# A change to a kernel

A Trainium2 kernel in raw Bass. Each change is traced through the code before it is run; then its result is given, and at the end why.

## The inputs

From the reference program:

~~~python
kernel_name = 'mk_flamingo_gated_d1_seqx_r4_26d503'
~~~

The reference program's inputs, by name, type and shape:

~~~text
x: float32 [4, 512, 512]
ctx_1024: float32 [4, 512, 256]
g_xattn: float32 [1]
g_ffn: float32 [1]
L0_xattn_in_proj_w: float32 [512, 256]
L0_xattn_conv_w: float32 [512, 4]
L0_xattn_conv_b: float32 [512]
L0_xattn_x_proj_w: float32 [48, 512]
L0_xattn_dt_proj_w: float32 [512, 16]
L0_xattn_dt_proj_b: float32 [512]
L0_xattn_A_log: float32 [512, 16]
L0_xattn_D: float32 [512]
L0_ffn_gate_weight: float32 [64, 512]
L0_ffn_inv_mapping: int32 [8, 8]
L0_ffn_mask_up_W: float32 [8, 512, 8]
L0_ffn_gate_W: float32 [8, 352, 512]
L0_ffn_gate_qa: float32 [8, 8, 8, 512]
L0_ffn_gate_qb: float32 [8, 8, 352, 8]
L0_ffn_gate_scale: float32 [8, 352]
L0_ffn_up_W: float32 [8, 352, 512]
L0_ffn_up_qa: float32 [8, 8, 8, 512]
L0_ffn_up_qb: float32 [8, 8, 352, 8]
L0_ffn_up_scale: float32 [8, 352]
L0_ffn_down_W: float32 [8, 512, 352]
L0_ffn_down_qa: float32 [8, 8, 8, 352]
L0_ffn_down_qb: float32 [8, 8, 512, 8]
L0_ffn_down_scale: float32 [8, 512]
L0_ffn_sh_gate_W: float32 [704, 512]
L0_ffn_sh_up_W: float32 [704, 512]
L0_ffn_sh_down_W: float32 [512, 704]
~~~

## The kernel

This version passes the check below. Parts that the changes do not touch are left out, as marked.

~~~python
from contextlib import ExitStack
import concourse.bass as bass
from concourse import mybir
F32 = mybir.dt.float32
F32R = mybir.dt.float32r
I32 = mybir.dt.int32
ALU = mybir.AluOpType
ACT = mybir.ActivationFunctionType
AX_X = mybir.AxisListType.X
P = 128
B, L, H = 4, 512, 512
HC = H // P
LC = L // P
DM = 256
NS, DR, TAPS = 16, 16, 4
NF, NK, NR = 8, 8, 8
# ... lines 17 to 19 left out
I = 352
IC = 3
# ... lines 22 to 24 left out
HALF = P // 2
GU = 2 * HC * I
D_W, D_QA, D_QB, D_S = 0, IC * H, IC * H + IC * P, IC * H + IC * P + H
D_SPLIT, D_ALL = D_S, D_S + H
PRE_IN, PRE_XP, PRE_DT, PRE_ALL = 0, 2 * H, 3 * H, 4 * H
# ... lines 30 to 32 left out
C_ID, C_MA, C_MB, C_E, C_AL, C_CW, C_CB, C_DB, C_D, C_GW, C_GX, C_GF, C_IO, C_ALL = (
    0, 128, 129, 130, 162, 226, 242, 246, 250, 254, 510, 511, 512, 513)
def gated_ssm_moe(nc, x, ctxT, gu, dd, pre, rr, cst, inv, out):
    with ExitStack() as ctx:
        def sb(name, shape, dt=F32):
            return ctx.enter_context(nc.sbuf_tensor(name, shape, dt))
        def sem(name):
            return ctx.enter_context(nc.semaphore(name))
        raw_gu = sb("raw_gu", [P, GU])
        raw_d = sb("raw_d", [P, D_ALL])
        raw_r = sb("raw_r", [P, R_ALL])
        gu_h, gu_l = sb("gu_h", [P, 2, HC, I], F32R), sb("gu_l", [P, 2, HC, I], F32R)
        d_h, d_l = sb("d_h", [P, D_SPLIT], F32R), sb("d_l", [P, D_SPLIT], F32R)
# ... lines 46 to 53 left out
        cwh, cbh = sb("cwh", [P, HC * TAPS]), sb("cbh", [P, HC])
# ... lines 55 to 58 left out
        xnT = sb("xnT", [P, HC, L])
        xe_h, xe_l = sb("xe_h", [P, HC, L], F32R), sb("xe_l", [P, HC, L], F32R)
        xt = sb("xt", [P, 2, L])
        wr_n, wr_c = sb("wr_next", [P, L]), sb("wr_cur", [P, L])
        rnd = sb("rnd", [P, L], F32R)
        ws = sb("ws", [P, L], F32R)
        soft_s = sb("soft_s", [P, L], F32R)
        aw = sb("aw", [P, L])
        aw_h, aw_l = sb("aw_h", [P, L], F32R), sb("aw_l", [P, L], F32R)
        daw_s = sb("daw_s", [P, L], F32R)
        tt = sb("tt", [P, 2, L])
        hh, hl = sb("hh", [P, IC, L], F32R), sb("hl", [P, IC, L], F32R)
        delta, du = sb("delta", [P, HC, L]), sb("du", [P, HC, L])
        yx = sb("yx", [P, HC, L + TAPS - 1])
        y = yx[:, :, TAPS - 1:]
# ... lines 74 to 90 left out
        wdT = aw[0:NE, :]
# ... lines 92 to 98 left out
        four = [b_g0, b_u0, b_g1, b_u1]
        ident = cs[:, C_ID:C_ID + P]
        dma_cst, dma_gu, dma_d, dma_r, dma_x, dma_ctx = (
            sem(n) for n in ("dma_cst", "dma_gu", "dma_d", "dma_r", "dma_x", "dma_ctx"))
        dma_out = sem("dma_out")
        set_dve, set_act = (
            sem(n) for n in ("set_dve", "set_act"))
        pool_scale_d, act_hi_d, dve_lo_d, pool_scale_r, act_hi_r, pool_lo_r = (
            sem(n) for n in ("pool_scale_d", "act_hi_d", "dve_lo_d", "pool_scale_r", "act_hi_r", "pool_lo_r"))
        act_hi_gu, pool_lo_g, pool_lo_u, act_mu, act_rsel = (
            sem(n) for n in ("act_hi_gu", "pool_lo_g", "pool_lo_u", "act_mu", "act_rsel"))
        dve_mu = sem("dve_mu")
        pe_qa, pe_gu, pe_wr, pe_xe, pe_dqa, pe_dn = (
            sem(n) for n in ("pe_qa", "pe_gu", "pe_wr", "pe_xe", "pe_dqa", "pe_dn"))
        pe_rep, act_ws, dve_ws, act_wrc, dve_xt, act_xe = (
            sem(n) for n in ("pe_rep", "act_ws", "dve_ws", "act_wrc", "dve_xt", "act_xe"))
        dve_xe, dve_aw, act_aw, dve_awl, act_daw, dve_daw = (
            sem(n) for n in ("dve_xe", "dve_aw", "act_aw", "dve_awl", "act_daw", "dve_daw"))
        act_tanh, dve_g2, dve_h, act_hh, dve_hl, dve_dn = (
            sem(n) for n in ("act_tanh", "dve_g2", "dve_h", "act_hh", "dve_hl", "dve_dn"))
        act_y = sem("act_y")
# ... lines 120 to 129 stand in the diff
            sem(n) for n in ("dve_s", "pe_dt", "act_abs", "act_relu", "act_ev", "dve_w"))
        act_ln, dve_y = (
            sem(n) for n in ("act_ln", "dve_y"))
        dve_stat, act_sqrt, dve_zh, act_tz, dve_z, dve_y3 = (
            sem(n) for n in ("dve_stat", "act_sqrt", "dve_zh", "act_tz", "dve_z", "dve_y3"))
        pe_yt, dve_x1, act_x1 = (
            sem(n) for n in ("pe_yt", "dve_x1", "act_x1"))
        dve_xn, pe_xnT, act_xnT, pe_lg = (
            sem(n) for n in ("dve_xn", "pe_xnT", "act_xnT", "pe_lg"))
        dve_rt, act_ex, pe_wdT, act_wdT, pe_fl, dve_ft = (
            sem(n) for n in ("dve_rt", "act_ex", "pe_wdT", "act_wdT", "pe_fl", "dve_ft"))
        act_fe, pe_sT, act_sr, act_sT, dve_sT = (
            sem(n) for n in ("act_fe", "pe_sT", "act_sr", "act_sT", "dve_sT"))
        def a_(b, e):
            return NX * b + e
        def r_(b, e):
            return NF * b + e
        def x_(b, e):
            return (NF + 1) * b + e
        def d_loaded(b, e):
            return 11 * b + 2 + e + (0 if isinstance(b, int) and b == B - 1 else 1)
        def pre_loaded(nb):
            return 1 if isinstance(nb, int) and nb == 0 else 11 * (nb - 1) + 2
# ... lines 153 to 161 left out
        ctx_h, ctx_l = [aw_h, daw_s], [aw_l, ws]
# ... lines 163 to 173 left out
        def _(sp):
            def load_gu(e):
                sp.dma_start(raw_gu[:], gu[e] if isinstance(e, int) else gu[bass.ds(e, 1)]
                             .rearrange("a p n -> (a p) n")).then_inc(dma_gu, 16)
            def load_d(e):
                sp.dma_start(raw_d[:], dd[e] if isinstance(e, int) else dd[bass.ds(e, 1)]
                             .rearrange("a p n -> (a p) n")).then_inc(dma_d, 16)
            def load_r(e):
                sp.dma_start(raw_r[:], rr[e] if isinstance(e, int) else rr[bass.ds(e, 1)]
                             .rearrange("a p n -> (a p) n")).then_inc(dma_r, 16)
            def load_pre():
                sp.dma_start(raw_d[:, 0:PRE_ALL], pre).then_inc(dma_d, 16)
            def of_batch(t, b):
                return t[b] if isinstance(b, int) else t[bass.ds(b, 1)].rearrange("a p n -> (a p) n")
            def load_x(b):
                src = x[b] if isinstance(b, int) else x[bass.ds(b, 1)].rearrange("a l h -> (a l) h")
                sp.dma_start(xu[:], src.rearrange("(c p) h -> p c h", p=P)).then_inc(dma_x, 16)
            def load_ctx(b):
# ... lines 192 to 198 stand in the diff
                    elif after == "experts":
                        load_d(0)
# ... lines 201 to 207 stand in the diff
                load_x(nb)
            def next_r(b, e, to):
                sp.wait_ge(pool_lo_r, r_(b, e) + 2)
                sp.wait_ge(dve_mu, r_(b, e) + 2)
                sp.wait_ge(act_rsel, r_(b, e) + 2)
                load_r(to)
            def next_gu(b, e, to):
                sp.wait_ge(pool_lo_u, a_(b, e) + 2)
                load_gu(to)
            sp.dma_start(cs[:], cst).then_inc(dma_cst, 16)
            sp.dma_start(inv_i[:], inv.partition_broadcast(NE)).then_inc(dma_cst, 16)
            sp.dma_start(dA[:], ctxT[0]).then_inc(dma_ctx, 16)
# ... lines 220 to 226 stand in the diff
            load_x(0)
            sp.wait_ge(pool_lo_r, 1)
            sp.wait_ge(dve_mu, 1)
            sp.wait_ge(act_rsel, 1)
            load_r(1)
            sp.wait_ge(pool_lo_u, 1)
# ... lines 233 to 235 left out
            def batch(b, after):
                last = after is None
                with sp.Fori(0, NF - 2) as e:
# ... lines 239 to 241 left out
                for e in range(NF - 2, NX):
# ... lines 243 to 249 left out
                    elif not last:
                        next_gu(b, e, e + 2 - NX)
                sp.wait_ge(dve_dn, LC * NX * (b + 1) + 1)
                dst = out[b] if isinstance(b, int) else out[bass.ds(b, 1)].rearrange("a l h -> (a l) h")
                sp.dma_start(dst.rearrange("(c p) h -> p c h", p=P), x1[:]).then_inc(dma_out, 16)
                if after == "pre":
                    first_d_and_x(b + 2)
            with sp.Fori(0, B - 2) as b:
# ... lines 258 to 260 left out
            sp.wait_ge(dma_out, 16 * (B + 1))
        @block.tensor
        def _(pe):
            mm = nc.tensor.matmul
            def replicate(nb, e, k):
                pe.wait_ge(dve_sel, ssm_rep(nb, e, k) + 1)
                pe.wait_ge(act_rep, ssm_rep(nb, e, k) + 1)
                mm(b_s[:], sel[:, k, :], s_st[:], start=True, stop=True).then_inc(pe_rep, 1)
            def in_proj(nb):
                pe.wait_ge(pool_ctx, 2 * (nb + 1))
                pe.wait_ge(dve_lo_in, nb + 1)
# ... lines 272 to 276 left out
                for m in range(HC):
                    n = 0
                    for c in range(DM // P):
                        o = PRE_IN + c * H + m * P
                        for w, v in three(d_h[:, o:o + P], d_l[:, o:o + P], ctx_h[c][:], ctx_l[c][:]):
                            i = mm(four[m][:], w, v, start=(n == 0), stop=(n == 5))
# ... lines 283 to 289 stand in the diff
                    o = PRE_XP + c * P
                    for w, v in three(d_h[:, o:o + P], d_l[:, o:o + P], u_h[c], u_l[c]):
                        i = mm(b_s[:], w, v, start=(n == 0), stop=(n == 11))
                        n += 1
                i.then_inc(pe_xd, 1)
                pe.wait_ge(dve_s, nb + 1)
                for m in range(HC):
                    o = PRE_DT + m * P
                    mm(b_dt[m][:], d_h[:, o:o + P], s_st[:], start=True, stop=False)
                    mm(b_dt[m][:], d_l[0:DR, o:o + P], s_st[0:DR, :], start=False, stop=True).then_inc(pe_dt, 1)
# ... lines 300 to 308 left out
            def xn_transposed(b, hcs):
                pe.wait_ge(dve_xn, LC * (b + 1))
                for hc in hcs:
                    if hc >= 2:
                        pe.wait_ge(act_xnT, HC * b + hc - 1)
                    for tc in range(LC):
                        i = nc.tensor.transpose(bt[hc % 2][:, tc * P:(tc + 1) * P],
                                                delta[:, tc, hc * P:(hc + 1) * P], ident)
                    i.then_inc(pe_xnT, 1)
            def logits(b):
                pe.wait_ge(act_xnT, HC * (b + 1))
                for tc in range(LC):
                    for c in range(HC):
                        i = mm(b_q[:, tc * NE:(tc + 1) * NE], xnT[:, c, tc * P:(tc + 1) * P], gw[:, c, :],
# ... lines 323 to 353 left out
            def body(b, e, last, routed, nxt, ssm, start=False):
                a, r = a_(b, e), (r_(b, e) if routed else None)
                xi = x_(b, e if routed else NF)
                if routed:
                    pe.wait_ge(pool_lo_r, r + 1)
                    n = 0
                    for c in range(HC):
                        pe.wait_ge(dve_xe, HC * xi + c + 1)
                        o = R_QA + c * P
                        for w, v in three(r_h[:, o:o + P], r_l[:, o:o + P], xe_h[:, c, :], xe_l[:, c, :]):
# ... lines 364 to 366 left out
                else:
                    pe.wait_ge(dve_xe, HC * xi + HC)
                for m in range(IC):
# ... lines 370 to 373 left out
                    for j, out_b in ((0, bg[m]), (1, bu[m])):
# ... lines 375 to 377 left out
                        for c in range(HC):
                            cols = slice(m * P, m * P + IW[m])
                            for w, v in three(gu_h[:, j, c, cols], gu_l[:, j, c, cols], xe_h[:, c, :], xe_l[:, c, :]):
                                i = mm(out_b[0:IW[m], :], w, v, start=(n == 0), stop=(n == 11 and not routed))
                                n += 1
                    if m < 2 and ssm:
                        replicate(b + 1, e, 2 + m)
                    if routed:
                        if m == 0:
                            pe.wait_ge(dve_awl, r + 1)
                        cols = slice(R_QB + m * P, R_QB + m * P + IW[m])
                        for k, (w, v) in enumerate(((r_h, aw_h), (r_h, aw_l), (r_l, aw_h))):
                            for j, out_b in ((0, bg[m]), (1, bu[m])):
                                rows = slice(j * HALF, (j + 1) * HALF)
                                i = mm(out_b[0:IW[m], :], w[rows, cols], v[rows, :], start=False, stop=(k == 2))
                    i.then_inc(pe_gu, 1)
                    if m == 1:
                        if nxt:
# ... lines 396 to 400 left out
                elif start:
                    y_transposed(b + 1, (0, 1))
                if nxt:
                    delta_xe(r + 1, LC * a + 1, (dve_h, IC * a + 2))
                def adapter_a(m):
                    pe.wait_ge(dve_hl, IC * a + m + 1)
                    k = slice(0, IW[m])
                    o = D_QA + m * P
                    n = 3 * m
                    for w, v in three(d_h[k, o:o + P], d_l[k, o:o + P], hh[k, m, :], hl[k, m, :]):
# ... lines 411 to 414 left out
                def down(tc, ms=range(IC)):
                    t = slice(tc * P, (tc + 1) * P)
                    for m in ms:
                        n = 3 * m
                        k = slice(0, IW[m])
                        o = D_W + m * H
                        for v, w in ((hh, d_h), (hl, d_h), (hh, d_l)):
                            i = mm(bd[tc][:], v[k, m, t], w[k, o:o + H], start=(n == 0),
                                   stop=(n == 8 and not routed))
                            n += 1
                        if m == IC - 1 and not routed:
                            i.then_inc(pe_dn, 1)
                def adapter_b(tc):
                    t = slice(tc * P, (tc + 1) * P)
# ... lines 429 to 435 stand in the diff
                    if nxt:
                        pe.wait_ge(dve_xt, HC * (r + 1) + 1)
                    down(0, range(IC - 1))
                    adapter_a(IC - 1)
                    down(0, [IC - 1])
# ... lines 441 to 455 stand in the diff
                    down(1, range(IC - 1))
                    if start and e == NX - 1:
                        logits(b + 1)
                    pe.wait_ge(dve_hl, IC * a + IC)
                    down(0, [IC - 1])
                    down(1, [IC - 1])
                    if start and e == NX - 2:
                        y_transposed(b + 1, (2, 3))
                    down(2)
                    down(3)
# ... lines 466 to 469 left out
            pe.wait_ge(act_d_u, HC)
            for dc in range(HC):
                mm(four[dc][:], ident, y[:, dc, :], start=True, stop=False, skip_group_check=True)
            replicate(0, 0, 0)
            replicate(0, 0, 1)
            def sum_states(e, stop):
# ... lines 476 to 485 stand in the diff
            with pe.Fori(0, NF - 1) as e:
                sum_states(e, False)
            sum_states(NF - 1, True)
            def bridge(b, pre):
# ... lines 490 to 493 left out
                if pre:
                    x_proj(b + 1)
                    replicate(b + 1, 0, 0)
                wrep(r_(b, 0))
                if pre:
                    replicate(b + 1, 0, 1)
                delta_xe(r_(b, 0), LC * a_(b, 0) + 1, (act_relu, HC * (b + 1) + 2) if pre else None)
                if pre:
                    pe.wait_ge(act_relu, HC * (b + 2))
            def batch(b, last, ssm):
                with pe.Fori(0, NF - 1) as e:
                    body(b, e, last, True, True, ssm)
                body(b, NF - 1, last, True, False, ssm)
# ... lines 507 to 519 left out
        def _(act):
            def f(out_, in_, func, **k):
                return nc.scalar.activation(out_, in_, func, **k)
            def rounded(out_, in_):
                return f(out_, in_, ACT.Copy)
            def split_d(loaded, routed, pe_ready, r=None):
                act.wait_ge(dma_d, 16 * loaded)
                if r is not None:
                    act.wait_ge(pool_scale_d, r + 1)
                for s_, v in pe_ready:
                    act.wait_ge(s_, v)
                n = D_SPLIT if routed else IC * H
                rounded(d_h[:, 0:n], raw_d[:, 0:n]).then_inc(act_hi_d, 1)
            def mu_conv(k, first):
# ... lines 534 to 537 left out
                rounded(rnd[:], raw).then_inc(act_mu, 1)
                act.wait_ge(act_mu, 2 * k + 1)
                f(raw, raw, ACT.Copy, scale=cs[:, C_MB:C_MB + 1]).then_inc(act_mu, 1)
                if not first:
                    act.wait_ge(pe_wr, k)
                rounded(r_sel[:], raw_r[:, R_SEL:R_SEL + P]).then_inc(act_rsel, 1)
            def split_r(k, a_done):
# ... lines 545 to 547 left out
                rounded(r_h[:], raw_r[:, 0:R_SPLIT]).then_inc(act_hi_r, 1)
            def split_gu(k, a_done):
# ... lines 550 to 552 left out
                for j in range(2):
                    rounded(gu_h[:, j], raw_gu[:, j * HC * I:(j + 1) * HC * I].rearrange("p (c i) -> p c i", c=HC)
                            ).then_inc(act_hi_gu, 1)
            def rep_copy(nb, e, k):
                act.wait_ge(pe_rep, ssm_rep(nb, e, k) + 1)
                n = 16 * nb + 2 * e + k // 2
                if k % 2 == 0:
                    act.wait_ge(pool_dbu, 4 * n + 4)
                    dst = b_rep[:, k // 2, :]
                else:
                    act.wait_ge(dve_p, 4 * n + 4)
                    dst = c_rep[:, k // 2, :]
                f(dst, b_s[:], ACT.Copy).then_inc(act_rep, 1)
            def exp_tile(nb, e, j):
# ... lines 567 to 571 left out
                f(dA[:, j % 2, :], delta[:, dc, :], ACT.Exp,
                  scale=col(a_neg, 2 * e + (dc * NS + k))).then_inc(act_da, 1)
            def wr_copy(r):
                act.wait_ge(pe_wr, r + 1)
                act.wait_ge(dve_mu, r + 1)
# ... lines 577 to 585 stand in the diff
                act.wait_ge(dma_ctx, 16 * (nb + 1))
                for c in range(DM // P):
                    rounded(ctx_h[c][:], dA[:, c, :]).then_inc(act_ctx, 1)
            def split_pre(nb):
                act.wait_ge(dma_d, 16 * pre_loaded(nb))
                if isinstance(nb, int):
                    if nb == 1:
                        act.wait_ge(pe_dt, HC)
# ... lines 594 to 609 stand in the diff
                    rounded(u_h[m], xu[:, m, :]).then_inc(act_u, 1)
            def x_proj(nb):
                act.wait_ge(pe_xd, nb + 1)
                rounded(rnd[HALF:P, :], b_s[HALF:P, :]).then_inc(act_rnd, 1)
                rounded(s_st[0:HALF, :], b_s[0:HALF, :]).then_inc(act_s, 1)
                for m in range(HC):
                    act.wait_ge(pe_dt, HC * nb + m + 1)
                    bias = cs[:, C_DB + m:C_DB + m + 1]
                    f(du[:, m, :], b_dt[m][:], ACT.Abs, bias=bias).then_inc(act_abs, 1)
                    f(delta[:, m, :], b_dt[m][:], ACT.Relu, bias=bias).then_inc(act_relu, 1)
                act.wait_ge(act_abs, HC * (nb + 1))
                f(du[:], du[:], ACT.Exp, scale=-1.0).then_inc(act_ev, 1)
            def softplus(nb):
# ... lines 623 to 625 left out
                for m in range(HC):
                    act.wait_ge(dve_w, 8 * nb + 4 + m // 2 + 1)
                    f(y[:, m, :], xu[:, m, :], ACT.Copy, scale=cs[:, C_D + m:C_D + m + 1]).then_inc(act_d_u, 1)
# ... lines 629 to 631 left out
            def tanh_z(b):
                act.wait_ge(dve_zh, LC * (b + 1))
                f(delta[:], xnT[:], ACT.Tanh).then_inc(act_tz, 1)
            def xnT_copy(b, hcs):
                for hc in hcs:
                    act.wait_ge(pe_xnT, HC * b + hc + 1)
                    f(xnT[:, hc, :], bt[hc % 2][:], ACT.Copy).then_inc(act_xnT, 1)
# ... lines 639 to 641 left out
            def bridge(b, pre):
# ... lines 643 to 651 left out
                rounded(rnd[HALF:P, :], b_s[HALF:P, :]).then_inc(act_sr, 1)
                rounded(soft_s[0:HALF, :], b_s[0:HALF, :]).then_inc(act_sT, 1)
# ... lines 654 to 656 left out
                if pre:
                    conv_tanh(b + 1)
                    x_proj(b + 1)
                    rep_copy(b + 1, 0, 0)
                wr_copy(r_(b, 0))
                if pre:
                    rep_copy(b + 1, 0, 1)
                xe_hi(b, 0, r_(b, 0))
                if pre:
                    softplus(b + 1)
            def body(b, e, last, routed, nxt, ssm, start=False, pre=False):
                a, r = a_(b, e), (r_(b, e) if routed else None)
                more_r = routed and not (last and not nxt)
                if routed:
                    act.wait_ge(act_ws, 3 * (r + 1))
                    f(wr_c[:], wr_n[:], ACT.Copy).then_inc(act_wrc, 1)
                if ssm:
# ... lines 674 to 676 left out
                if routed:
                    act.wait_ge(dve_aw, 2 * r + 1)
                    rounded(aw_h[:], aw[:]).then_inc(act_aw, 1)
                if ssm:
                    exp_tile(b + 1, e, 1)
                split_d(d_loaded(b, e), routed, [(pe_dn, LC * a + 1)], r)
                if ssm:
                    exp_tile(b + 1, e, 2)
                    rep_copy(b + 1, e, 2)
                if start:
                    root(2 * (b + 1) + e - NF)
                def tanh(m):
# ... lines 689 to 692 left out
                    f(tt[0:w, m % 2, :], bg[m][0:w, :], ACT.Tanh, scale=0.5).then_inc(act_tanh, 1)
                def h_hi(m):
                    w = IW[m]
                    act.wait_ge(dve_h, IC * a + m + 1)
                    rounded(hh[0:w, m, :], tt[0:w, m % 2, :]).then_inc(act_hh, 1)
# ... lines 698 to 701 left out
                elif start and pre:
                    round_ctx(b + 2)
                if ssm:
                    exp_tile(b + 1, e, 3)
                    rep_copy(b + 1, e, 3)
                tanh(1)
                if ssm:
                    exp_tile(b + 1, e, 4)
                h_hi(1)
                if ssm:
                    exp_tile(b + 1, e, 5)
                if nxt:
                    wr_copy(r + 1)
                if start and e == NX - 1:
                    xnT_copy(b + 1, (0, 1))
                tanh(2)
                h_hi(2)
# ... lines 719 to 735 stand in the diff
                    split_gu(a + 1, IC * (a + 1))
                if ssm:
                    exp_tile(b + 1, e, 7)
                    if nxt:
                        rep_copy(b + 1, e + 1, 0)
                        rep_copy(b + 1, e + 1, 1)
# ... lines 742 to 753 left out
            mu_conv(0, True)
            split_r(0, None)
            split_gu(0, None)
            rep_copy(0, 0, 0)
            rep_copy(0, 0, 1)
# ... lines 759 to 770 stand in the diff
            act.wait_ge(y_added, PRIME_Y + 64)
            for dc in range(HC):
                f(y[:, dc, :], four[dc][:], ACT.Copy).then_inc(act_y, 1)
            def batch(b, last, ssm, pre):
                with act.Fori(0, NF - 1) as e:
                    body(b, e, last, True, True, ssm)
                body(b, NF - 1, last, True, False, ssm)
# ... lines 778 to 793 left out
        def _(pool):
            v = nc.gpsimd
            def lo(out_, raw, hi):
                return v.tensor_tensor(out_, raw, hi.bitcast(F32), ALU.subtract)
            def scale_d(b, e):
                pool.wait_ge(dma_d, 16 * d_loaded(b, e))
                v.tensor_tensor(raw_d[:, D_QB:D_QB + H], raw_d[:, D_QB:D_QB + H], raw_d[:, D_S:D_S + H],
                                ALU.mult).then_inc(pool_scale_d, 1)
            def scale_r(k):
                pool.wait_ge(dma_r, 16 * (k + 1))
                v.tensor_tensor(raw_r[:, R_QB:R_QB + I], raw_r[:, R_QB:R_QB + I], raw_r[:, R_S:R_S + I],
                                ALU.mult).then_inc(pool_scale_r, 1)
            def split_r(k):
                pool.wait_ge(act_hi_r, k + 1)
                lo(r_l[:], raw_r[:, 0:R_SPLIT], r_h[:]).then_inc(pool_lo_r, 1)
            def split_gu(k):
                for j, s_ in enumerate((pool_lo_g, pool_lo_u)):
                    pool.wait_ge(act_hi_gu, 2 * k + j + 1)
                    lo(gu_l[:, j], raw_gu[:, j * HC * I:(j + 1) * HC * I].rearrange("p (c i) -> p c i", c=HC),
                       gu_h[:, j]).then_inc(s_, 1)
            def dbu(nb, e, j, ring):
                t = ssm_tile(nb, e, j)
                if j == 0:
                    pool.wait_ge(dve_y, nb + 1)
                if j % 4 == 0:
# ... lines 819 to 824 stand in the diff
                    lo(ctx_l[c][:], dA[:, c, :], ctx_h[c][:]).then_inc(pool_ctx, 1)
            def add_y(nb, e, j):
                if j == 0:
                    pool.wait_ge(act_d_u, HC * (nb + 1))
                pool.wait_ge(dve_p, ssm_tile(nb, e, j) + 9)
                yd = y[:, j % 4, :]
                v.tensor_tensor(yd, yd, ring[j % 2], ALU.add).then_inc(y_added, 1)
            def body(b, e, last, routed, nxt, ssm, start=False):
                a, r = a_(b, e), (r_(b, e) if routed else None)
                if routed:
                    scale_d(b, e)
                more_r = routed and not (last and not nxt)
                if more_r:
                    scale_r(r + 1)
                if ssm:
# ... lines 840 to 847 left out
                    split_gu(a + 1)
                if ssm:
                    add_y(b + 1, e, 6)
                    add_y(b + 1, e, 7)
# ... lines 852 to 857 stand in the diff
            with pool.Fori(0, NF) as e:
                for j in range(8):
                    dbu(0, e, j, ring_0)
            def batch(b, last, ssm, pre):
                with pool.Fori(0, NF - 1) as e:
                    body(b, e, last, True, True, ssm)
                body(b, NF - 1, last, True, False, ssm)
                body(b, NF, last, False, False, False)
                if pre:
# ... lines 867 to 874 stand in the diff
        def _(dve):
            v = nc.vector
            tt_ = v.tensor_tensor
            def stt(out_, a, s_, b_, op0, op1):
                return v.scalar_tensor_tensor(out=out_, in0=a, scalar=s_, in1=b_, op0=op0, op1=op1)
            def lo(out_, whole, hi):
                return tt_(out_, whole, hi.bitcast(F32), ALU.subtract)
# ... lines 882 to 891 left out
            def selectors(nb, e, ks):
                for k in ks:
                    v.tensor_scalar(sel[:, k, :], ones[:], col(cs, 2 * e + (C_E + (k % 2) * NS + k // 2)), None,
                                    ALU.mult).then_inc(dve_sel, 1)
            def tile(nb, e, j, ring):
# ... lines 897 to 900 left out
                v.tensor_tensor_scan(w, dA[:, j % 2, :], w, 0.0, ALU.mult, ALU.add).then_inc(dve_scan, 1)
# ... lines 902 to 904 left out
                tt_(w, w, c_rep[:, j // 4, :], ALU.mult).then_inc(dve_p, 1)
            def stats(u, src, half):
                step = chain(dve_stat, STAT_STEPS * u)
                step(carrier(0), False)
                for c in range(LC):
                    step(v.bn_stats(bst[:, c, :], src[:, c, :]), c == LC - 1)
# ... lines 911 to 913 left out
                step(v.tensor_scalar(st[:, 0, :], mv[:, :, 1], EPS, None, ALU.add))
                dve.wait_ge(act_sqrt, u + 1)
                step(v.reciprocal(st[:, 2, :], st[:, 1, :]))
                step(tt_(st[:, 3, :], st[:, 0, :], st[:, 2, :], ALU.mult))
                step(tt_(st[:, 4, :], st[:, 1, :], st[:, 3, :], ALU.add))
                step(v.reciprocal(st[:, 5, :], st[:, 4, :]))
                step(v.tensor_scalar(st[:, 6, :], st[:, 5, :], 1.0 if half else 2.0, None, ALU.mult))
                step(stt(st[:, 7, :], mv[:, :, 0], -1.0, st[:, 6, :], ALU.mult, ALU.mult))
            def normed(dst, src, c):
                return v.tensor_scalar(dst[:, c, :], src[:, c, :], st[:, 6, c:c + 1], st[:, 7, c:c + 1],
                                       ALU.mult, ALU.add)
# ... lines 925 to 948 stand in the diff
                for m in range(HC):
                    dve.wait_ge(act_tc, HC * nb + m + 1)
                    stt(xu[:, m, :], du[:, m, :], 1.0, delta[:, m, :], ALU.add, ALU.mult).then_inc(dve_u, 1)
                for m in range(HC):
                    dve.wait_ge(act_u, HC * nb + m + 1)
                    tt_(u_l[m], xu[:, m, :], u_h[m].bitcast(F32), ALU.subtract).then_inc(dve_ul, 1)
            def lo_state(nb):
                dve.wait_ge(act_rnd, nb + 1)
                dve.wait_ge(act_s, nb + 1)
                lo(s_st[HALF:P, :], b_s[HALF:P, :], rnd[HALF:P, :]).then_inc(dve_s, 1)
            def one_plus(nb):
                dve.wait_ge(act_ev, nb + 1)
                for q in range(2):
                    v.tensor_scalar(w_e[q][:], du[:, 2 * q:2 * q + 2, :], 1.0, None, ALU.add).then_inc(dve_w, 1)
            def softplus(nb):
                half = [slice(0, 2), slice(2, 4)]
                for q in range(2):
                    dve.wait_ge(act_ln, 2 * nb + q + 1)
                    stt(w_e[q][:], w_e[q][:], 1.0, du[:, half[q], :], ALU.subtract, ALU.subtract).then_inc(dve_w, 1)
# ... lines 968 to 971 left out
                for q in range(2):
                    dve.wait_ge(dve_w, 8 * nb + 4 + q + 1)
                    tt_(delta[:, half[q], :], delta[:, half[q], :], w_e[q][:], ALU.add).then_inc(dve_w, 1)
                dve.wait_ge(dve_w, 8 * nb + 8)
                tt_(du[:], delta[:], xu[:], ALU.mult).then_inc(dve_y, 1)
            def norm_z(b):
                for c in range(LC):
                    normed(xnT, xu, c).then_inc(dve_zh, 1)
            def y_gated(b):
                dve.wait_ge(act_tz, b + 1)
                stt(xnT[:], delta[:], 1.0, xnT[:], ALU.add, ALU.mult).then_inc(dve_z, 1)
# ... lines 983 to 985 left out
                tt_(du[:], y, xnT[:], ALU.mult).then_inc(dve_y3, 1)
            def add_ssm(b, lc):
                dve.wait_ge(pe_yt, LC * b + lc + 1)
                stt(xu[:, lc, :], bt[lc % 2][:], tgx[:], xu[:, lc, :], ALU.mult, ALU.add).then_inc(dve_x1, 1)
            def norm_x1(b):
                for c in range(LC):
                    normed(delta, xu, c).then_inc(dve_xn, 1)
            def route(b):
# ... lines 994 to 1000 left out
                step(v.tensor_reduce(mx[:], s_, AX_X, ALU.add))
                step(v.reciprocal(mx[:], mx[:]))
                step(tt_(s_, s_, mx[:].unsqueeze(2).broadcast_to([P, LC, NE]), ALU.mult))
# ... lines 1004 to 1011 left out
            def flat_weights(b):
# ... lines 1013 to 1017 left out
                step(v.tensor_scalar(fz, flat, 0.0, -1e9, ALU.is_equal, ALU.mult))
                step(tt_(fz, fz, flat, ALU.add))
# ... lines 1020 to 1022 left out
                step(v.tensor_reduce(g1[:], fz, AX_X, ALU.add))
                step(v.reciprocal(g1[:], g1[:]))
                step(v.tensor_reduce(g2[:], flat, AX_X, ALU.add))
                step(v.tensor_scalar(scal[:].rearrange("p c f -> p (c f)"), g2[:], tgf[:], None, ALU.mult))
                step(tt_(fz, fz, g1[:].unsqueeze(2).broadcast_to(bc), ALU.mult))
                step(v.tensor_copy(soft2, fv.rearrange("p (c n) -> p c n", c=LC).unsqueeze(2)
                                   .broadcast_to([P, LC, 2, NE])))
            def lo_soft(b):
                dve.wait_ge(act_sr, b + 1)
                dve.wait_ge(act_sT, b + 1)
                lo(soft_s[HALF:P, :], b_s[HALF:P, :], rnd[HALF:P, :]).then_inc(dve_sT, 1)
            def bridge(b, pre):
                if pre:
# ... lines 1036 to 1042 stand in the diff
                    u_parts(b + 1)
                    lo_state(b + 1)
                    selectors(b + 1, 0, (0, 1))
                    one_plus(b + 1)
                ws_lo(r_(b, 0))
                xe_sum(b, 0, r_(b, 0), 0)
                xe(b, 0, r_(b, 0))
# ... lines 1050 to 1052 left out
            def ws_lo(r):
                dve.wait_ge(act_ws, 3 * r + 3)
                lo(ws[HALF:P, :], b_q[HALF:P, :], rnd[HALF:P, :]).then_inc(dve_ws, 1)
            def split_d(split_count, routed):
                dve.wait_ge(act_hi_d, split_count)
                n = D_SPLIT if routed else IC * H
                lo(d_l[:, 0:n], raw_d[:, 0:n], d_h[:, 0:n]).then_inc(dve_lo_d, 1)
            def mask_up(k, first):
                dve.wait_ge(act_mu, 2 * k + 2)
                if not first:
                    dve.wait_ge(pe_xe, HC * k)
                stt(mu[:], rnd[:].bitcast(F32), cs[:, C_MA:C_MA + 1], raw_r[:, R_MU:R_MU + H], ALU.mult, ALU.add
                    ).then_inc(dve_mu, 1)
            def xe(b, e, r):
                for c in range(1, HC):
# ... lines 1068 to 1073 stand in the diff
                    dve.wait_ge(dve_xe, HC * x_(b, e) + c - 1)
                tt_(xt[:, c % 2, :], bx[c][:], xnT[:, c, :], ALU.add).then_inc(dve_xt, 1)
            def xe_lo(b, e, c):
                dve.wait_ge(act_xe, HC * x_(b, e) + c + 1)
                lo(xe_l[:, c, :], xt[:, c % 2, :], xe_h[:, c, :]).then_inc(dve_xe, 1)
            def body(b, e, last, routed, nxt, ssm, start=False):
                a, r = a_(b, e), (r_(b, e) if routed else None)
                if routed:
                    dve.wait_ge(pe_qa, r + 1)
                    dve.wait_ge(act_wrc, r + 1)
                    tt_(aw[:], b_q[:], wr_c[:], ALU.mult).then_inc(dve_aw, 1)
                    dve.wait_ge(act_aw, r + 1)
                    lo(aw_l[:], aw[:], aw_h[:]).then_inc(dve_awl, 1)
                if routed and not (last and not nxt):
                    mask_up(r + 1, False)
                def hidden(m):
# ... lines 1090 to 1092 left out
                    stt(t, t, 1.0, bg[m][0:w, :], ALU.add, ALU.mult).then_inc(dve_g2, 1)
                    dve.wait_ge(dve_g2, IC * a + m + 1)
                    stt(t, t, 0.5, bu[m][0:w, :], ALU.mult, ALU.mult).then_inc(dve_h, 1)
                    if m == IC - 1 and nxt:
                        xe_sum(b, e + 1, r + 1, 0)
# ... lines 1098 to 1100 left out
                    lo(hl[0:w, m, :], t, hh[0:w, m, :]).then_inc(dve_hl, 1)
                def tiles(*js):
                    if ssm:
                        for j in js:
                            tile(b + 1, e, j, ring)
                def add_down(tc):
                    dve.wait_ge(pe_dn, LC * a + tc + 2)
                    s_ = col(scal[:].rearrange("p c f -> p (c f)"), tc * NF + e) if routed else tgf[:]
                    stt(x1[:, tc, :], bd[tc][:], s_, x1[:, tc, :], ALU.mult, ALU.add).then_inc(dve_dn, 1)
# ... lines 1110 to 1112 left out
                elif start:
                    dve.wait_ge(dve_x1, LC * (b + 2))
                    stats(2 * (b + 1) + 1, xu, False)
                tiles(0)
                if ssm:
                    selectors(b + 1, e, (2, 3))
                    if nxt:
# ... lines 1120 to 1126 stand in the diff
                    norm_x1(b + 1)
                tiles(2, 3)
                hidden(1)
                if start and e == NF:
                    y_gated(b + 1)
                tiles(4)
                if nxt:
                    ws_lo(r + 1)
# ... lines 1135 to 1150 stand in the diff
                    route(b + 1)
                tiles(6)
                add_down(0)
                add_down(1)
                if start and e == NF:
# ... lines 1156 to 1171 left out
            v.tensor_scalar(cwh[:], cs[:, C_CW:C_CW + HC * TAPS], 0.5, None, ALU.mult).then_inc(set_dve, 1)
            v.tensor_scalar(cbh[:], cs[:, C_CB:C_CB + HC], 0.5, None, ALU.mult).then_inc(set_dve, 1)
            v.tensor_copy(inv_f[:], inv_i[:]).then_inc(set_dve, 1)
            dve.wait_ge(set_dve, 7)
            v.tensor_scalar(pm[:], inv_f[:], cs[0:NE, C_IO:C_IO + 1], None, ALU.is_equal).then_inc(set_dve, 1)
# ... lines 1177 to 1183 stand in the diff
            one_plus(0)
            softplus(0)
            mask_up(0, True)
            selectors(0, 0, (0, 1))
            def tiles_0(e, more):
                for j in range(8):
                    tile(0, e, j, ring_0)
                    if j == 0:
                        selectors(0, e, (2, 3))
                        if more:
# ... lines 1194 to 1197 left out
            def batch(b, last, ssm):
                with dve.Fori(0, NF - 1) as e:
                    body(b, e, last, True, True, ssm)
                body(b, NF - 1, last, True, False, ssm)
# ... lines 1202 to 1220 left out
def kernel(**inputs):
# ... lines 1222 to 1241 left out
    for f in range(NF):
# ... lines 1243 to 1249 left out
        qs = np.concatenate([np.broadcast_to(w[n][f], (HALF, I)) for n in ("gate_scale", "up_scale")])
        mup = np.repeat(w["mask_up_W"][f].T, NR, 0)
        p_, c_ = np.arange(P)[:, None] % HALF, np.arange(P)[None, :] % HALF
        selr = (p_ == f * NK + c_ // NR).astype(f32)
        rr.append(np.concatenate([chunks(qa.T), qb, qs, np.concatenate([mup, mup]), selr], 1))
    for s in range(2):
        rows = slice(s * I, (s + 1) * I)
# ... lines 1257 to 1260 left out
    xp[:, 0:DR + 2 * NS] = xp[:, HALF:HALF + DR + 2 * NS] = m["x_proj_w"].T
    dt = np.zeros((P, H), f32)
    dt[0:DR] = dt[HALF:HALF + DR] = m["dt_proj_w"].T
# ... lines 1264 to 1266 left out
    cst = np.concatenate([
        np.eye(P), 1 * (i % NR == 0) - 1 * ((i < HALF) & (i % NR == 1)), (i < HALF) & (i % NR == 1), i % HALF == DR + j,
# ... lines 1269 to 1283 left out
~~~

## The check

Each version is built for the chip and then run in the instruction-level simulator with its race detector on. The run must end, and the outputs must be finite and agree with the reference within bounds. A version can fail by a data race, a semaphore race, a deadlock, NaN or inf, wrong values, a read of memory that it has not written, or a refusal by the build. The simulator fills memory that was never written with NaN and refuses most reads of bytes that still belong to an earlier tile. The race detector takes semaphore waits and drains, with what follows from them, as order. Queue order serves between TensorE's matmuls and transposes, except in the row-tile case below; on another engine it does not order a compute instruction's write after an earlier compute instruction's read, whatever the distance. It also counts as data races, when nothing orders them, two engines on one PSUM bank and 32-partition quadrant, reads included; two matmuls from different row tiles of one tiling mode into one bank and quadrant; and two Pool instructions in which different Q7 cores both read or both write the same 16 partitions, the cores being counted from each operand's start partition. A wait on an engine's compute instruction covers its earlier compute instructions. Most reads of SBUF or PSUM bytes last written under another tensor's name are refused, padding included.

## Change 1, to the kernel above

~~~diff
--- before.py
+++ after.py
@@ -120,10 +120,11 @@
         dve_sel, act_rep, act_da, pool_dbu, dve_scan, dve_p = (
             sem(n) for n in ("dve_sel", "act_rep", "act_da", "pool_dbu", "dve_scan", "dve_p"))
         y_added = sem("y_added")
-        act_hi_in, dve_lo_in, act_d_u = (
-            sem(n) for n in ("act_hi_in", "dve_lo_in", "act_d_u"))
+        act_hi_in, dve_lo_in, act_hi_x, pool_lo_x, act_d_u = (
+            sem(n) for n in ("act_hi_in", "dve_lo_in", "act_hi_x", "pool_lo_x", "act_d_u"))
         act_ctx, pool_ctx, pe_in, act_xs, dve_cv, act_tc = (
             sem(n) for n in ("act_ctx", "pool_ctx", "pe_in", "act_xs", "dve_cv", "act_tc"))
+        act_cv = sem("act_cv")
         dve_u, act_u, dve_ul, pe_xd, act_rnd, act_s = (
             sem(n) for n in ("dve_u", "act_u", "dve_ul", "pe_xd", "act_rnd", "act_s"))
         dve_s, pe_dt, act_abs, act_relu, act_ev, dve_w = (
@@ -192,7 +193,7 @@
                 sp.wait_ge(dve_scan, PRIME + 64 * b)
                 sp.dma_start(dA[:], of_batch(ctxT, b)).then_inc(dma_ctx, 16)
             def next_d(b, e, after):
-                sp.wait_ge(dve_lo_d, d_loaded(b, e))
+                sp.wait_ge(dve_lo_d, a_(b, e) + 1)
                 if isinstance(e, int) and e == NX - 1:
                     if after == "pre":
                         load_pre()
@@ -201,7 +202,7 @@
                 else:
                     load_d(e + 1)
             def first_d_and_x(nb):
-                sp.wait_ge(dve_lo_d, pre_loaded(nb))
+                sp.wait_ge(pool_lo_x, nb + 1)
                 load_d(0)
                 sp.wait_ge(act_d_u, HC * (nb + 1))
                 sp.wait_ge(dve_y, nb + 1)
@@ -220,7 +221,8 @@
             load_pre()
             load_r(0)
             load_gu(0)
-            sp.wait_ge(dve_lo_d, 1)
+            sp.wait_ge(pool_lo_x, 1)
+            sp.wait_ge(dve_lo_in, 1)
             load_pre()
             sp.wait_ge(dve_y, 1)
             sp.wait_ge(act_d_u, HC)
@@ -283,7 +285,7 @@
                             n += 1
                     i.then_inc(pe_in, 1)
             def x_proj(nb):
-                pe.wait_ge(dve_lo_d, pre_loaded(nb))
+                pe.wait_ge(pool_lo_x, nb + 1)
                 n = 0
                 for c in range(HC):
                     pe.wait_ge(dve_ul, HC * nb + c + 1)
@@ -429,7 +431,7 @@
                     mm(bd[tc][:], daw_s[:, t], d_h[:, D_QB:D_QB + H], start=False, stop=False)
                     mm(bd[tc][:], daw_s[0:HALF, t], d_l[0:HALF, D_QB:D_QB + H],
                        start=False, stop=True).then_inc(pe_dn, 1)
-                pe.wait_ge(dve_lo_d, d_loaded(b, e))
+                pe.wait_ge(dve_lo_d, a_(b, e) + 1)
                 if routed:
                     adapter_a(0)
                     adapter_a(1)
@@ -441,15 +443,17 @@
                     if nxt:
                         pe.wait_ge(dve_xt, HC * (r + 1) + 2)
                     down(1)
+                    down(2)
+                    if nxt and ssm:
+                        replicate(b + 1, e + 1, 0)
                     pe.wait_ge(dve_daw, r + 2)
-                    pe.wait_ge(act_daw, r + 1)
-                    adapter_b(0)
-                    adapter_b(1)
-                    for tc in (2, 3):
-                        if nxt and ssm:
-                            replicate(b + 1, e + 1, tc - 2)
-                        down(tc)
+                    pe.wait_ge(act_daw, 2 * r + 2)
+                    for tc in range(3):
                         adapter_b(tc)
+                    if nxt and ssm:
+                        replicate(b + 1, e + 1, 1)
+                    down(3)
+                    adapter_b(3)
                 else:
                     pe.wait_ge(dve_hl, IC * a + IC - 1)
                     down(0, range(IC - 1))
@@ -476,10 +480,10 @@
                 for j in range(8):
                     if j == 0:
                         replicate(0, e, 2)
-                    elif j == 1:
                         replicate(0, e, 3)
-                    elif j in (4, 5) and not stop:
-                        replicate(0, e + 1, j - 4)
+                    elif j == 4 and not stop:
+                        replicate(0, e + 1, 0)
+                        replicate(0, e + 1, 1)
                     pe.wait_ge(dve_p, ssm_tile(0, e, j) + 9)
                     mm(four[j % 4][:], ident, ring_0[j % 4], start=False, stop=(stop and j >= 4),
                        skip_group_check=True).then_inc(y_added, 1)
@@ -577,9 +581,9 @@
                 f(wr_n[:], b_q[:], ACT.Copy).then_inc(act_ws, 1)
                 rounded(rnd[HALF:P, :], b_q[HALF:P, :]).then_inc(act_ws, 1)
                 rounded(ws[0:HALF, :], b_q[0:HALF, :]).then_inc(act_ws, 1)
-            def xe_hi(b, e, r):
+            def xe_hi(b, e, r, cs_=range(HC)):
                 xi = x_(b, e)
-                for c in range(HC):
+                for c in cs_:
                     act.wait_ge(dve_xt, HC * r + c + 1)
                     rounded(xe_h[:, c, :], xt[:, c % 2, :]).then_inc(act_xe, 1)
             def round_ctx(nb):
@@ -594,16 +598,18 @@
                 else:
                     act.wait_ge(pe_dn, LC * NX * (nb - 1) + 1)
                 rounded(d_h[:, 0:PRE_XP], raw_d[:, 0:PRE_XP]).then_inc(act_hi_in, 1)
-                rounded(d_h[:, PRE_XP:PRE_ALL], raw_d[:, PRE_XP:PRE_ALL]).then_inc(act_hi_d, 1)
+                rounded(d_h[:, PRE_XP:PRE_ALL], raw_d[:, PRE_XP:PRE_ALL]).then_inc(act_hi_x, 1)
             def in_proj(nb):
                 if not (isinstance(nb, int) and nb == 0):
                     act.wait_ge(dve_y3, nb)
                 for m in range(HC):
                     act.wait_ge(pe_in, HC * nb + m + 1)
                     f(y[:, m, :], four[m][:], ACT.Copy).then_inc(act_xs, 1)
+                    f(delta[:, m, :], four[m][:], ACT.Identity, bias=cbh[:, m:m + 1],
+                      scale=cwh[:, m * TAPS + TAPS - 1:m * TAPS + TAPS]).then_inc(act_cv, 1)
             def conv_tanh(nb):
                 for m in range(HC):
-                    act.wait_ge(dve_cv, 16 * nb + 8 * (m // 2) + 6 + m % 2 + 1)
+                    act.wait_ge(dve_cv, 12 * nb + 6 * (m // 2) + 4 + m % 2 + 1)
                     f(du[:, m, :], delta[:, m, :], ACT.Tanh).then_inc(act_tc, 1)
                 for m in range(HC):
                     act.wait_ge(dve_u, HC * nb + m + 1)
@@ -719,17 +725,20 @@
                 if start and e == NX - 1:
                     xnT_copy(b + 1, (2, 3))
                     exp_scores(b + 1)
-                if nxt:
-                    xe_hi(b, e + 1, r + 1)
-                elif routed:
-                    for c in range(HC):
+                def next_x(c):
+                    if nxt:
+                        xe_hi(b, e + 1, r + 1, (c,))
+                    elif routed:
                         rounded(xe_h[:, c, :], xnT[:, c, :]).then_inc(act_xe, 1)
+                for c in range(HC - 1):
+                    next_x(c)
+                if routed:
+                    act.wait_ge(dve_aw, 2 * r + 2)
+                    rounded(rnd[HALF:P, :], aw[HALF:P, :]).then_inc(act_daw, 1)
+                    rounded(daw_s[0:HALF, :], aw[0:HALF, :]).then_inc(act_daw, 1)
+                next_x(HC - 1)
                 if more_r:
                     split_r(r + 1, IC * (a + 1))
-                if routed:
-                    act.wait_ge(dve_aw, 2 * r + 2)
-                    rounded(daw_s[0:HALF, :], aw[0:HALF, :]).then_inc(act_daw, 1)
-                    rounded(rnd[HALF:P, :], aw[HALF:P, :]).then_inc(act_daw, 1)
                 if ssm:
                     exp_tile(b + 1, e, 6)
                 if not (last and isinstance(e, int) and e == NX - 1):
@@ -759,12 +768,10 @@
             def tiles_0(e, more):
                 for j in range(8):
                     exp_tile(0, e, j)
-                    if j == 1:
-                        rep_copy(0, e, 2)
-                        rep_copy(0, e, 3)
-                    elif j == 5 and more:
-                        rep_copy(0, e + 1, 0)
-                        rep_copy(0, e + 1, 1)
+                    if j in (1, 2):
+                        rep_copy(0, e, j + 1)
+                    elif j in (5, 6) and more:
+                        rep_copy(0, e + 1, j - 5)
             with act.Fori(0, NF - 1) as e:
                 tiles_0(e, True)
             tiles_0(NF - 1, False)
@@ -819,6 +826,10 @@
                     pool.wait_ge(act_rep, ssm_rep(nb, e, j // 2) + 2)
                 pool.wait_ge(y_added, PRIME_Y + t + 1 - len(ring))
                 v.tensor_tensor(ring[j % len(ring)], du[:, j % 4, :], b_rep[:, j // 4, :], ALU.mult).then_inc(pool_dbu, 1)
+            def split_x_dt(nb):
+                pool.wait_ge(act_hi_x, nb + 1)
+                o = slice(PRE_XP, PRE_ALL)
+                lo(d_l[:, o], raw_d[:, o], d_h[:, o]).then_inc(pool_lo_x, 1)
             def split_ctx(nb):
                 for c in range(DM // P):
                     pool.wait_ge(act_ctx, 2 * nb + c + 1)
@@ -852,6 +863,7 @@
             v.memset(pad[:, 5:6], 0.0).then_inc(pool_dbu, 8)
             v.memset(pad[:, 6:7], 0.0).then_inc(y_added, PRIME_Y)
             split_ctx(0)
+            split_x_dt(0)
             scale_r(0)
             split_r(0)
             split_gu(0)
@@ -867,8 +879,10 @@
                     split_ctx(b + 2)
                 body(b, NF + 1, last, False, False, False)
             split_ctx(1)
+            split_x_dt(1)
             with pool.Fori(0, B - 2) as b:
                 batch(b, False, True, True)
+                split_x_dt(b + 2)
             batch(B - 2, False, True, False)
             batch(B - 1, True, False, False)
         @block.vector
@@ -925,24 +939,19 @@
             def split_in(nb):
                 dve.wait_ge(act_hi_in, nb + 1)
                 lo(d_l[:, 0:PRE_XP], raw_d[:, 0:PRE_XP], d_h[:, 0:PRE_XP]).then_inc(dve_lo_in, 1)
-            def split_x_dt(nb):
-                dve.wait_ge(act_hi_d, pre_loaded(nb))
-                o = slice(PRE_XP, PRE_ALL)
-                lo(d_l[:, o], raw_d[:, o], d_h[:, o]).then_inc(dve_lo_d, 1)
             def conv(nb):
                 for pair in range(HC // 2):
-                    for j in range(TAPS):
-                        k = TAPS - 1 - j
+                    for j in range(TAPS - 1):
+                        k = TAPS - 2 - j
                         for m in (2 * pair, 2 * pair + 1):
                             w = cwh[:, m * TAPS + k:m * TAPS + k + 1]
                             src = yx[:, m, k:k + L]
                             if j == 0:
+                                dve.wait_ge(act_cv, HC * nb + m + 1)
                                 dve.wait_ge(act_xs, HC * nb + m + 1)
-                                v.tensor_scalar(delta[:, m, :], src, w, cbh[:, m:m + 1], ALU.mult, ALU.add
-                                                ).then_inc(dve_cv, 1)
                             else:
-                                dve.wait_ge(dve_cv, 16 * nb + 8 * pair + 2 * (j - 1) + m % 2 + 1)
-                                stt(delta[:, m, :], src, w, delta[:, m, :], ALU.mult, ALU.add).then_inc(dve_cv, 1)
+                                dve.wait_ge(dve_cv, 12 * nb + 6 * pair + 2 * (j - 1) + m % 2 + 1)
+                            stt(delta[:, m, :], src, w, delta[:, m, :], ALU.mult, ALU.add).then_inc(dve_cv, 1)
             def u_parts(nb):
                 if not (isinstance(nb, int) and nb == 0):
                     dve.wait_ge(act_x1, nb)
@@ -1036,7 +1045,6 @@
                     split_in(b + 1)
                 flat_weights(b)
                 if pre:
-                    split_x_dt(b + 1)
                     conv(b + 1)
                 lo_soft(b)
                 if pre:
@@ -1068,6 +1076,9 @@
                     xe_sum(b, e, r, c)
                     xe_lo(b, e, c - 1)
                 xe_lo(b, e, HC - 1)
+            def xe_shared(b, c):
+                dve.wait_ge(act_xe, HC * x_(b, NF) + c + 1)
+                lo(xe_l[:, c, :], xnT[:, c, :], xe_h[:, c, :]).then_inc(dve_xe, 1)
             def xe_sum(b, e, r, c):
                 dve.wait_ge(pe_xe, HC * r + c + 1)
                 if c >= 2:
@@ -1120,7 +1131,7 @@
                         selectors(b + 1, e + 1, (0, 1))
                 tiles(1)
                 hidden(0)
-                split_d(d_loaded(b, e), routed)
+                split_d(a_(b, e) + 1, routed)
                 if start and e == NF:
                     norm_z(b + 1)
                 elif start:
@@ -1135,16 +1146,28 @@
                 tiles(5)
                 hidden(2)
                 if nxt:
-                    xe(b, e + 1, r + 1)
+                    xe_sum(b, e + 1, r + 1, 1)
+                    xe_lo(b, e + 1, 0)
+                    xe_sum(b, e + 1, r + 1, 2)
+                    xe_lo(b, e + 1, 1)
                 elif routed:
-                    for c in range(HC):
-                        dve.wait_ge(act_xe, HC * x_(b, NF) + c + 1)
-                        lo(xe_l[:, c, :], xnT[:, c, :], xe_h[:, c, :]).then_inc(dve_xe, 1)
+                    xe_shared(b, 0)
+                    xe_shared(b, 1)
                 if routed:
                     dve.wait_ge(pe_dqa, r + 1)
                     tt_(aw[:], b_q[:], wr_c[:], ALU.mult).then_inc(dve_aw, 1)
-                    dve.wait_ge(act_daw, 2 * r + 2)
+                if nxt:
+                    xe_sum(b, e + 1, r + 1, 3)
+                elif routed:
+                    xe_shared(b, 2)
+                if routed:
+                    dve.wait_ge(act_daw, 2 * r + 1)
                     lo(daw_s[HALF:P, :], aw[HALF:P, :], rnd[HALF:P, :]).then_inc(dve_daw, 1)
+                if nxt:
+                    xe_lo(b, e + 1, 2)
+                    xe_lo(b, e + 1, 3)
+                elif routed:
+                    xe_shared(b, 3)
                 if start and e == NF:
                     add_ssm(b + 1, 1)
                 elif start:
@@ -1177,7 +1200,6 @@
             dve.wait_ge(set_act, 3)
             v.tensor_scalar(a_neg[:], a_neg[:], -1.0, None, ALU.mult).then_inc(set_dve, 1)
             split_in(0)
-            split_x_dt(0)
             conv(0)
             u_parts(0)
             lo_state(0)
~~~

### Trace

1. The hunks, in order.
   - Semaphores: `act_hi_x`, `pool_lo_x` and `act_cv` are new.
   - SP `next_d` waits `dve_lo_d` at `a_+1`. `first_d_and_x` waits `pool_lo_x` instead of `dve_lo_d`. The startup second `load_pre()` waits `pool_lo_x` 1 and `dve_lo_in` 1.
   - PE `x_proj` waits `pool_lo_x`, and the body waits `dve_lo_d` at `a_+1`. `down(2)` moves ahead of the `dve_daw` wait, the `act_daw` wait becomes `2*r+2`, and the replicates into `b_s` move.
   - PE `sum_states`: replicates 2 and 3 at j=0, 0 and 1 at j=4.
   - ACT: `xe_hi` takes a list of c, `split_pre` increments `act_hi_x`, and `in_proj` adds an Identity pass into `delta`. `conv_tanh` gets new counts, the `rnd`/`daw_s` pair is swapped and moved, and the `tiles_0` copies move.
   - Pool: new `split_x_dt`, on `raw_d`, `d_h` and `d_l`.
   - DVE: `split_x_dt` is removed, `conv` has three taps, and the `xe` pieces interleave with `aw`/`daw_s`.

2. Conv counts. Per batch there are 2 pairs × 3 taps × 2 = 12 `dve_cv` increments. For nb=0, m=0 ends at 5 and m=1 at 6, and the tanh waits 0+0+4+0+1=5 and 6. For m=2 it waits 11, and m=3 waits 12. The inner waits agree: pair 1, j=1, m=2 waits 6+0+0+1=7, the first increment of that pair. The tap index runs 2, 1, 0, and ACT supplies tap 3 with `cwh[:, m*TAPS+TAPS-1]` and bias `cbh`. Its source is the PSUM value that y receives, and `yx[:, m, 3:3+L]` is y. The arithmetic matches.

3. Who orders ACT's read of `cwh`/`cbh`? They are DVE writes made before `split_in(0)`. The Identity follows `act.wait_ge(pe_in, ...)`, and PE had waited `dve_lo_in`, so the setup writes are covered. Old readers of `delta` in a bridge are PE transposes, which precede the `pe_in` matmuls on PE. DVE reads of `delta` come after `act_cv`. Closed.

4. Startup replicates: can PE at j=0 hang? Replicate 3 needs the copy of replicate 2, which ACT issues after tile 1's exp. That copy waits `pool_dbu` 4(2e+1)+4=8e+8, which with the initial 8 means all dbu of earlier e. Those need only `y_added` from tiles PE has passed, and `act_rep` and `dve_y` counts already reached. At j=4, replicate 1 needs copy 0, issued after exp 5, which depends on scans of tiles whose ring slots are already released. Selectors 2 and 3 follow DVE tile 0, which needs nothing from PE's j=0 matmul. No cycle.

5. Does `down(2)` overwrite a bank DVE still reads? It now runs with only `dve_xt` at +2, while `xe_sum(...,2)` reads `bx[2]`. The bank list is left out, but the printed order narrows it. `delta_xe` runs before `hidden(2)` frees bg[2]/bu[2], and b_q and b_s are in use, so bx is likely none of these. In the shared path, `down(0)` and `down(1)` start before `dve_hl` IC, so bd[0] and bd[1] are not the m=2 banks. `y_transposed(...,(2,3))` is followed directly by `down(2)` and `down(3)`, so those targets are not the bt banks. That points to bd[2] and bd[3] being the m=2 banks, freed by `pe.wait_ge(dve_hl, IC*a+m+1)` at m=2 in `adapter_a`. This is inferred; no fault is shown here.

6. The daw path at r=0. ACT waits `dve_aw` 2, writes `rnd` upper (`act_daw` 1), then `daw_s` lower (2). DVE waits 1 and subtracts `rnd`, so the swapped order suits that count. PE waits 2 and `dve_daw` 2, so both halves are covered. At r=5 the values are 11 for DVE, and 12 and 7 for PE. DVE no longer waits for ACT's `daw_s` read of `aw`. DVE's next write of `aw` waits `act_wrc` r+2, a later ACT instruction, and a wait covers earlier ones. Closed.

7. The xe interleave. DVE runs sum0, sum1, lo0, sum2, lo1, aw, sum3, daw lo, lo2, lo3. ACT runs x0, x1, x2, daw pair, x3. sum2 needs lo0 and sum3 needs lo1; lo3 needs x3, which needs sum3. `aw` needs `pe_dqa`, whose `adapter_a(2)` needs `dve_hl` from `hidden(2)`, already past. No cycle. In the last routed body, shared 0, 1, then 2, then 3 face the same ACT order and meet no cycle.

8. Counts after the split. `dve_lo_d` and `act_hi_d` now get increments only from `split_d`: one per body, `a_+1` everywhere. `pool_lo_x` and `act_hi_x` get one per batch, `nb+1`. For the d_l write by Pool, ACT waited `pe_dn` LC*NX*(nb-1)+1 (or `pe_dt` for nb=1) before `act_hi_x`, so PE's old reads of `d_l` are finished. `x_proj`'s read of `d_h` is covered because Pool waited `act_hi_x`.

9. Who releases `raw_d` for `load_d(0)`? Two engines now subtract from it after ACT rounds it. DVE `split_in` reads `raw_d[:, 0:PRE_XP]`, columns 0 to 1023, and increments `dve_lo_in`. Pool reads columns 1024 to 2047 and increments `pool_lo_x`. Previously both reads were on DVE, `split_in` first, so waiting `dve_lo_d` at `pre_loaded(nb)` covered both.

10. The startup reload waits both: `sp.wait_ge(pool_lo_x, 1)` and `sp.wait_ge(dve_lo_in, 1)`. `first_d_and_x` has only `sp.wait_ge(pool_lo_x, nb + 1)` and then `load_d(0)`, which writes all of `raw_d`. Is `split_in(nb)` ordered by another route?

11. Take b=0, nb=2. SP has waited `dve_dn` LC*NX*1+1, the end of batch 0. DVE's `split_in(2)` stands in `bridge(1, pre)`, after batch 0 in DVE order, so that wait does not reach it. SP then waits `pool_lo_x` 3. Pool's `split_x_dt(2)` stands right after `batch(0)` on Pool and waits `act_hi_x` 3. ACT raises that right after `act_hi_in` 3 in `split_pre(2)`, whose printed waits are `dma_d` and `pe_dn` 4·NX+1. None of these waits on `dve_lo_in` 3, and PE's wait for it is in `in_proj`, which feeds neither.

12. SP's other waits in `batch(0)` (`dve_lo_d`, `dve_scan`, `pool_lo_u`, `dve_mu`, `act_rsel`, `pool_lo_r`) belong to bodies before the bridge, so none follows `split_in(2)`. The later waits on `act_d_u` and `dve_y` in `first_d_and_x` come after `load_d(0)` is issued. The DMA write of columns 0 to 1023 and the DVE read therefore have no order between them. A call for nb=1 would be in left-out lines; the nb=b+2 call is printed.

13. Weighing: step 9's missing order exists on every schedule, because a happens-before detector needs no unlucky timing. If the DMA wins, `d_l` for in_proj is also wrong, but the unordered pair is met first. Step 5 is only inferred from bank use and shows no fault. No deadlock or build refusal appears; Pool's new operands are all SBUF. The forecast is a data race on `raw_d` between `load_d(0)` and `split_in`.

Verdict before the run: it fails with a data race (chance of passing: 8 in 100).

### Result

The version failed with a data race.

~~~text
RaceCondition: Single-core race (core 0)
WRITE(raw_d) without proper synchronization with prior op READ(raw_d) which is DVE instruction #273, but this WRITE is only synchronized with DVE instructions through #272. The current op is SDMA packets on HWDGE queue of SP (qSPDynamicHW) engines 0,1,2,3,4,5,6,7,8,9,10,11,12,13,14,15 (#11 on engine 0).
Prior Instruction I-5533 : DVE TensorTensor wait:S[act_hi_in]>=2 out=[dt.float32r@d_l_set:[[2432, 128], [1, 1024]]] in=[dt.float32@raw_d_set:[[2944, 128], [1, 1024]], dt.float32@d_h_set:[[2432, 128], [1, 1024]]] op=AluOpType.subtract  update:S[dve_lo_in]++1
Current Instruction I-73 :  SP DMACopy wait:S[pool_lo_x]>=2 out=[dt.float32@raw_d_set:[[2944, 128], [1, 2944]]] in=[dt.float32@in_dd_set:[[2944, 128], [1, 2944]]] queue=qSPDynamicHW mode=Copy oob_is_err=True cce_op=AluOpType.bypass single_packet=False ant_dge_precooked=True  update:S[dma_d]+=16
~~~

## Trying a fix

Steps 9 to 12 found this: I-5533 is `split_in(1)` reading `raw_d` columns 0 to 1023 (DVE #273), and I-73 is `load_d(0)` behind only `pool_lo_x` 2. `first_d_and_x` needs the DVE count too, as the startup reload has.

~~~diff
--- before.py
+++ after.py
@@ -204,4 +204,5 @@
             def first_d_and_x(nb):
                 sp.wait_ge(pool_lo_x, nb + 1)
+                sp.wait_ge(dve_lo_in, nb + 1)
                 load_d(0)
                 sp.wait_ge(act_d_u, HC * (nb + 1))
~~~

`split_in` increments `dve_lo_in` once per batch, so `nb + 1` names exactly the read in question, for nb=1 and for the later calls. The old wait stood for a later DVE instruction in the same bridge, so a new cycle is unlikely. The remaining risk is a second race that the stop hid, in the banks that `down(2)` writes or in the new `delta` pass; the printed waits seem to cover both. Chance of passing: 83 in 100.

The patched version passed the check.

The pass confirms that the second wait was the missing order, and no fault hid behind it; the patched version was not run on a chip. The patch cures the fault and takes back no part of the change. It gives up only the start of `load_d(0)` before `split_in` ends, which the old wait did not allow either. The forecast's word on the `down(2)` banks rested on left-out lines. The startup reload already has both waits.

## Why change 1 failed

The deciding rule comes from the check: a wait on an engine's compute instruction covers that engine's earlier compute instructions, and another engine's only as far as those instructions had themselves waited for it. Before the change both subtractions stood on DVE, `split_in` first, so one count protected both reads. A chip is exposed too: the Trainium skill's architecture page calls unsynced concurrent access to one memory a real hazard, and an early DMA would make `d_l` wrong for `in_proj`.

The trace in hindsight. Steps 9 to 12 decided it and hold. Step 11 worked the case nb=2; the run stopped at nb=1, a call that step 12 left to omitted lines, and the mechanism is the same. The nb=2 pair itself is not reported by a run. Step 5 rested on left-out bank lists and was an inference. The patched version keeps everything else, so its pass shows that the check finds nothing against what steps 3 to 8 examined, the moved `down(2)` and the interleaved `xe` pieces among it.

To carry over. When one of two subtractions that read a DMA-loaded buffer moves to another engine, check that every reload of that buffer is ordered after both readers, by its own waits or by waits that those lead back to; one engine's last increment covers the other's read only where that engine had waited for it.
